# Block-quantised context product with residual, then a top-4 mixed-expert feed-forward

A Trainium2 kernel in raw Bass, and a series of changes to it. Each change is traced through the code, then its result is given.

The kernel walks `TILES` tiles of 128 rows, four per batch, with `eng.Fori` over all batches but the last and Python integers for the last one. For each tile the vector engine normalises and quantises `x`, the tensor engine multiplies it with the quantised context, and a second normalisation feeds routing, five gate/up pairs and a down projection whose fp16 operands are split into high and low parts. The scalar engine evacuates most transposes from PSUM, applies Silu and Exp, and issues the output DMAs; the pool engine does cross-partition maxima and powers; the sync engine issues the loads. Buffers such as `hs`, `hT` and `basis` (the same memory as `y`) are reused every tile, while `y_out` and `hid` have two slots chosen by `j % 2`. Every order between engines, and much of the order within one engine, comes from counting semaphores, most of whose awaited values are computed from the tile index.

## The inputs

The reference program's inputs, by name, type and shape:

~~~text
x: float32 [4, 512, 512]
ctx_2048: float32 [4, 512, 512]
L0_ffn_w_router: float32 [512, 128]
L0_ffn_w_gate: float32 [512, 2048]
L0_ffn_w_up: float32 [512, 2048]
L0_ffn_w_down: float32 [256, 512]
L0_ffn_amplitudes: float32 [128, 8, 2]
L0_ffn_expert_scale: float32 [128]
L0_ffn_shared_w_gate: float32 [512, 512]
L0_ffn_shared_w_up: float32 [512, 512]
L0_ffn_shared_w_down: float32 [512, 512]
~~~

## The kernel

This version passes the check below.

~~~python
from contextlib import ExitStack
import concourse.bass as bass
from concourse import mybir
ALU = mybir.AluOpType
ACT = mybir.ActivationFunctionType
AX = mybir.AxisListType
F32 = mybir.dt.float32
F16 = mybir.dt.float16
BF16 = mybir.dt.bfloat16
U32 = mybir.dt.uint32
I32 = mybir.dt.int32
ABSMAX = bass.bass_isa.ReduceOp.absmax
P = 128
EXPONENT = 0x7F800000
FP8_MAX = 448.0
FP8_TINY = 2.0 ** -6
ROUND = 1.5 * 2.0 ** 20
ACT_EPS = 1e-4
W_EPS = 1e-6
LN_EPS = 1e-5
TOP_EPS = 1e-8
LN_GAIN = 2.0 ** 10
TO_2_14 = 2.0 ** -14
SMALLEST = 1e-30
class Chain:
    def __init__(self, eng, sem, per_tile, t):
        self.eng, self.sem, self.per_tile, self.base, self.n = eng, sem, per_tile, per_tile * t, 0
    def did(self, instruction):
        instruction.then_inc(self.sem, 1)
        self.n += 1
    def sync(self, back=0):
        self.eng.wait_ge(self.sem, self.base + (self.n - back))
    def end(self):
        assert self.n == self.per_tile, (self.n, self.per_tile)
def settle(eng, passed):
    eng.sem_inc(passed, 1)
def wait_at(eng, sem, value):
    if not isinstance(value, int) or value > 0:
        eng.wait_ge(sem, value)
def build(nc, x, ctx, w_router, w_gate, w_up, w_down, amplitudes, expert_scale,
          s_gate, s_up, s_down, out):
    B, S, D = x.shape
    E = w_router.shape[1]
    I = w_down.shape[0]
    K = w_gate.shape[1] // I
    TOPK = 4
    KC = D // P
    NB = S // P
    TILES = B * NB
    CW = 512
    KPC = CW // I
    PAIRS = K // KPC
    IS = s_gate.shape[1]
    HW = I + IS
    HC = HW // P
    CHUNKS = 2 + 2 * (PAIRS + 1)
    DOWN = CHUNKS - 1
    assert IS == CW and D == CW and E == P and NB == 4
    STEPS = TILES // NB
    x_t = x.rearrange("b s d -> (b s) d")
    ctx_t = ctx.rearrange("b s d -> (b s) d")
    out_t = out.rearrange("b s d -> (b s) d")
    with ExitStack() as stack:
        def sb(name, shape, dt=F32):
            return stack.enter_context(nc.sbuf_tensor(name, shape, dt))
        def sem(name):
            return stack.enter_context(nc.semaphore(name))
        stage = sb("stage", [P, 3, HC * CW])
        wr = [sb(f"router_{h}", [P, KC, E], F16) for h in ("hi", "lo")]
        wgu = [sb(f"gate_up_{h}", [P, 2 * (PAIRS + 1), KC, CW], F16) for h in ("hi", "lo")]
        wd = [sb(f"down_{h}", [P, HC, D], F16) for h in ("hi", "lo")]
        w_max = sb("w_max", [P, CHUNKS])
        w_all = sb("w_all", [P, CHUNKS])
        w_tmp = sb("w_tmp", [P, CHUNKS])
        w_unscale = sb("w_unscale", [P, CHUNKS])
        w_scale = sb("w_scale", [P, CHUNKS])
        w_back = sb("w_back", [P, CHUNKS])
        ident32 = sb("ident32", [P, P])
        ident16 = sb("ident16", [P, P], F16)
        identb = sb("identb", [P, P], BF16)
        iota_i = sb("iota_i", [P, P], I32)
        iota = sb("iota", [P, P])
        minus_half = sb("minus_half", [P, 1])
        amp = sb("amp", [P, K, 2])
        amp_sq = sb("amp_sq", [P, K, 2])
        power = sb("power", [P, K])
        power_sum = sb("power_sum", [P, 2])
        escale = sb("escale", [P, 1])
        mix = sb("mix", [P, K])
        ctx_in = sb("ctx_in", [P, NB, D])
        ctx_max = sb("ctx_max", [P, KC])
        ctx_all = sb("ctx_all", [P, KC])
        ctx_safe = sb("ctx_safe", [P, KC])
        ctx_rec = sb("ctx_rec", [P, KC])
        ctx_mul = sb("ctx_mul", [P, KC])
        round_v = sb("round_v", [P, D])
        round_m = sb("round_m", [P, D])
        ctx_q = sb("ctx_q", [P, D], BF16)
        ctx_qT = sb("ctx_qT", [P, B, KC, S], BF16)
        ctx_scale = sb("ctx_scale", [P, TILES, KC])
        x_in = sb("x_in", [P, 2, D])
        stat = sb("stat", [P, 6])
        mv = sb("mv", [P, 2])
        var = sb("var", [P, 1])
        rstd = sb("rstd", [P, 1])
        y = sb("y", [P, D])
        x_max = sb("x_max", [P, KC])
        x_safe = sb("x_safe", [P, KC])
        x_rec = sb("x_rec", [P, KC])
        x_mul = sb("x_mul", [P, KC])
        x_scale = sb("x_scale", [P, KC])
        x_q = sb("x_q", [P, D], BF16)
        x_qT = sb("x_qT", [P, KC, P], BF16)
        both_scale = sb("both_scale", [P, NB, KC])
        x2 = sb("x2", [P, 2, D])
        stat2 = sb("stat2", [P, 6])
        mv2 = sb("mv2", [P, 2])
        var2 = sb("var2", [P, 1])
        rstd2 = sb("rstd2", [P, 1])
        gain2 = sb("gain2", [P, 1])
        y2 = sb("y2", [P, D])
        z = [sb(f"z_{h}", [P, D], F16) for h in ("hi", "lo")]
        zT = [sb(f"zT_{h}", [P, 2, KC, P], F16) for h in ("hi", "lo")]
        logit = sb("logit", [P, E])
        top8 = sb("top8", [P, 8])
        idx8 = sb("idx8", [P, 8], U32)
        idx = sb("idx", [P, TOPK])
        neg_max = sb("neg_max", [P, 1])
        prob = sb("prob", [P, E])
        prob_sum = sb("prob_sum", [P, 1])
        picked = [sb(f"picked{i}", [P, E]) for i in range(2)]
        weight = sb("weight", [P, E])
        weight_sum = sb("weight_sum", [P, 1])
        denom = sb("denom", [P, 1])
        inv_denom = sb("inv_denom", [P, 1])
        weightT = sb("weightT", [P, P])
        coef = sb("coef", [P, K])
        silu = sb("silu", [P, 2, CW])
        basis = y
        hid = sb("hid", [P, 2, HW])
        hid_max = sb("hid_max", [P, 1])
        hid_tmp = sb("hid_tmp", [P, 1])
        hid_unscale = sb("hid_unscale", [P, 1])
        hid_scale = sb("hid_scale", [P, 1])
        out_scale = sb("out_scale", [P, 1])
        hs = [sb(f"hs_{h}", [P, HW], F16) for h in ("hi", "lo")]
        hT = [sb(f"hT_{h}", [P, HC, P], F16) for h in ("hi", "lo")]
        y_out = sb("y_out", [P, 2, D])
        def bank(name):
            return stack.enter_context(nc.psum_tensor(name, [P, 512], F32))
        gate_ps = [bank("gate0"), bank("gate1")]
        up_ps = [bank("up0"), bank("up1")]
        turn_ps = [bank("turn0"), bank("turn1")]
        even_ps, odd_ps = bank("even"), bank("odd")
        turned = [t[:].bitcast(F16) for t in turn_ps]
        stage_in = [sem(f"stage_in{i}") for i in range(3)]
        small_in = sem("small_in")
        ctx_loaded = [sem(f"ctx_loaded{i}") for i in range(NB)]
        x_loaded = [sem(f"x_loaded{i}") for i in range(2)]
        made = sem("made")
        consts = sem("consts")
        passed_dve, passed_pool = sem("passed_dve"), sem("passed_pool")
        mix_step = sem("mix_step")
        w_maxed, w_reduced = sem("w_maxed"), sem("w_reduced")
        w_step, w_hi_done, w_ready = sem("w_step"), sem("w_hi_done"), sem("w_ready")
        ctx_maxed, ctx_reduced = sem("ctx_maxed"), sem("ctx_reduced")
        ctx_step, ctx_turned, ctx_kept = sem("ctx_step"), sem("ctx_turned"), sem("ctx_kept")
        stat_step, rstd_done = sem("stat_step"), sem("rstd_done")
        xq_step, x_turned, x_kept = sem("xq_step"), sem("x_turned"), sem("x_kept")
        att_full, att_step, both_done = sem("att_full"), sem("att_step"), sem("both_done")
        ln_step, rstd2_done = sem("ln_step"), sem("rstd2_done")
        z_hi_done, z_turned, z_kept = sem("z_hi_done"), sem("z_turned"), sem("z_kept")
        logit_full, top_step, exp_done = sem("logit_full"), sem("top_step"), sem("exp_done")
        weight_turned, weightT_kept = sem("weight_turned"), sem("weightT_kept")
        coef_full, coef_done = sem("coef_full"), sem("coef_done")
        gate_full, up_full, silu_done = sem("gate_full"), sem("up_full"), sem("silu_done")
        pair_read, mix_acc = sem("pair_read"), sem("mix_acc")
        hid_step, h_hi_done = sem("hid_step"), sem("h_hi_done")
        h_turned, h_kept = sem("h_turned"), sem("h_kept")
        down_full, down_read = sem("down_full"), sem("down_read")
        stored = [sem(f"stored{i}") for i in range(2)]
        CTX_STEPS, STAT_STEPS, XQ_STEPS, ATT_STEPS, LN_STEPS = 9, 3, 10, 16, 6
        TOP_STEPS, HID_STEPS, W_STEPS, MIX_STEPS, MIX_ACC = 12, 6, 4, 4, 8
        def use(t, p):
            return (PAIRS + 1) * t + (1 + p)
        def parity(j, p):
            return (j + 1 + p) % 2
        def chunk(p):
            return 1 + 2 * (p + 1)
        def by_batch(eng, step):
            with eng.Fori(0, STEPS - 1) as b:
                for j in range(NB):
                    step(b, j, False)
            for j in range(NB):
                step(STEPS - 1, j, True)
        def w_part(h, n):
            if n == 0:
                return wr[h][:].rearrange("p c w -> p (c w)")
            if n == DOWN:
                return wd[h][:].rearrange("p c w -> p (c w)")
            return wgu[h][:, n - 1].rearrange("p c w -> p (c w)")
        def w_staged(n):
            width = KC * E if n == 0 else HC * D if n == DOWN else KC * CW
            return stage[:, n % 3, 0:width]
        block = stack.enter_context(nc.Block())
        @block.sync
        def _(sp):
            def load_ctx(b, j):
                if not isinstance(b, int) or b > 0:
                    sp.wait_ge(ctx_step, CTX_STEPS * (b * NB + j - NB) + 5)
                sp.dma_start(ctx_in[:, j, :], ctx_t[bass.ds((b * NB + j) * P, P), :]
                             ).then_inc(ctx_loaded[j], 16)
            def load_x(t, j):
                if not isinstance(t, int) or t >= 2:
                    sp.wait_ge(att_step, ATT_STEPS * (t - 2) + NB)
                sp.dma_start(x_in[:, j % 2, :], x_t[bass.ds(t * P, P), :]).then_inc(x_loaded[j % 2], 16)
            def load_chunk(n):
                if n >= 3:
                    sp.wait_ge(w_ready, n - 2)
                slot = stage[:, n % 3, :]
                def put(dst0, src):
                    kc = src.shape[0] // P
                    w = src.shape[1]
                    sp.dma_start(slot[:, dst0:dst0 + kc * w].rearrange("p (c w) -> p c w", c=kc),
                                 src.rearrange("(c p) w -> p c w", p=P)).then_inc(stage_in[n % 3], 16)
                if n == 0:
                    put(0, w_router)
                elif n == DOWN:
                    put(0, w_down)
                    put(I // P * D, s_down)
                else:
                    src = (s_gate, s_up) if n <= 2 else (w_gate, w_up)
                    col = 0 if n <= 2 else (n - 3) // 2 * CW
                    put(0, src[(n - 1) % 2][:, col:col + CW])
            load_ctx(0, 0)
            load_x(0, 0)
            for j in range(1, NB):
                load_ctx(0, j)
            load_chunk(0)
            sp.dma_start(amp[:], amplitudes).then_inc(small_in, 16)
            sp.dma_start(escale[:], expert_scale.rearrange("(e o) -> e o", o=1)).then_inc(small_in, 16)
            load_chunk(1)
            load_chunk(2)
            load_x(1, 1)
            for n in range(3, CHUNKS):
                load_chunk(n)
            def step(b, j, last):
                if not last:
                    load_ctx(b + 1, j)
                if not last or j + 2 < NB:
                    load_x(b * NB + (j + 2), j)
            by_batch(sp, step)
        @block.gpsimd
        def _(pool):
            nc.gpsimd.memset(minus_half[:], -0.5).then_inc(made, 1)
            nc.gpsimd.iota(iota_i[:], [[1, P]], base=0, channel_multiplier=0).then_inc(made, 1)
            nc.gpsimd.memset(ident32[:], 0.0).then_inc(made, 1)
            pool.wait_ge(made, 3)
            nc.gpsimd.affine_select(out=ident32[:], in_=ident32[:], compare_op=ALU.not_equal, fill=1.0,
                                    base=0, pattern=[[-1, P]], channel_multiplier=1).then_inc(made, 1)
            def reduce_ctx(c):
                pool.wait_ge(ctx_maxed, c + 1)
                settle(pool, passed_pool)
                nc.gpsimd.partition_all_reduce(ctx_all[:], ctx_max[:], P, ABSMAX).then_inc(ctx_reduced, 1)
            def reduce_w(n):
                pool.wait_ge(w_maxed, n + 1)
                nc.gpsimd.partition_all_reduce(w_all[:, n:n + 1], w_max[:, n:n + 1], P, ABSMAX
                                               ).then_inc(w_reduced, 1)
            def rstd_of(t):
                pool.wait_ge(stat_step, STAT_STEPS * (t + 1))
                nc.gpsimd.tensor_tensor(rstd[:], var[:], minus_half[:], ALU.pow).then_inc(rstd_done, 1)
            def rstd2_of(t):
                pool.wait_ge(ln_step, LN_STEPS * t + 3)
                nc.gpsimd.tensor_tensor(rstd2[:], var2[:], minus_half[:], ALU.pow).then_inc(rstd2_done, 1)
            reduce_ctx(0)
            rstd_of(0)
            for c in range(1, NB):
                reduce_ctx(c)
            reduce_w(0)
            reduce_w(1)
            rstd2_of(0)
            for n in range(2, CHUNKS):
                reduce_w(n)
            def step(b, j, last):
                t = b * NB + (j + 1)
                if not last:
                    reduce_ctx((b + 1) * NB + j)
                if not last or j + 1 < NB:
                    rstd_of(t)
                    rstd2_of(t)
            by_batch(pool, step)
        @block.scalar
        def _(act):
            def split_w(n):
                act.wait_ge(w_step, W_STEPS * (n + 1))
                dst = w_part(0, n)
                nc.scalar.activation(dst, w_staged(n), ACT.Copy, scale=w_scale[:, n:n + 1]
                                     ).then_inc(w_hi_done, 1)
            def keep_ctx(b, j):
                act.wait_ge(ctx_turned, b * NB + (j + 1))
                nc.scalar.copy(ctx_qT[:, b, :, j * P:(j + 1) * P] if isinstance(b, int) else
                               ctx_qT[:, bass.ds(b, 1), :, j * P:(j + 1) * P].rearrange("p o c n -> p (o c) n"),
                               turned[0].bitcast(BF16)[:, 0:KC * P].rearrange("p (c n) -> p c n", c=KC)
                               ).then_inc(ctx_kept, 1)
            def keep_x(t):
                act.wait_ge(x_turned, t + 1)
                wait_at(act, att_full, KC * t)
                nc.scalar.copy(x_qT[:].rearrange("p c n -> p (c n)"), turned[1].bitcast(BF16)[:, 0:KC * P]
                               ).then_inc(x_kept, 1)
            def z_hi(t):
                act.wait_ge(ln_step, LN_STEPS * t + 5)
                wait_at(act, z_turned, 2 * t)
                nc.scalar.copy(z[0][:], y2[:]).then_inc(z_hi_done, 1)
            def keep_z(t, j):
                for h in range(2):
                    act.wait_ge(z_turned, 2 * t + (h + 1))
                    nc.scalar.copy(zT[h][:, j % 2].rearrange("p c n -> p (c n)"), turned[h][:, 0:KC * P]
                                   ).then_inc(z_kept, 1)
            def exps(t):
                act.wait_ge(top_step, TOP_STEPS * t + 5)
                nc.scalar.activation(prob[:], logit[:], ACT.Exp, bias=neg_max[:], accum_out=prob_sum[:]
                                     ).then_inc(exp_done, 1)
            def silus(t, j, p):
                k, par = use(t, p), parity(j, p)
                act.wait_ge(gate_full, k + 1)
                wait_at(act, pair_read, k)
                n = chunk(p)
                if isinstance(t, int) and t == 0:
                    act.wait_ge(w_step, W_STEPS * (n + 1))
                nc.scalar.activation(silu[:, par, :], gate_ps[par][:], ACT.Silu, scale=w_back[:, n:n + 1]
                                     ).then_inc(silu_done, 1)
            def h_hi(s, j):
                act.wait_ge(hid_step, HID_STEPS * s + 4)
                nc.scalar.activation(hs[0][:], hid[:, j % 2, :], ACT.Copy, scale=hid_scale[:]
                                     ).then_inc(h_hi_done, 1)
            def keep_h(s):
                for h in range(2):
                    act.wait_ge(h_turned, 2 * s + (h + 1))
                    nc.scalar.copy(hT[h][:].rearrange("p c n -> p (c n)"), turned[h][:, 0:HW]
                                   ).then_inc(h_kept, 1)
            def store(s, j):
                act.wait_ge(down_read, s + 2)
                act.dma_start(out_t[bass.ds(s * P, P), :], y_out[:, j % 2, :]).then_inc(stored[j % 2], 16)
            act.sem_inc(stored[0], 16)
            act.sem_inc(stored[1], 16)
            for c in range(NB):
                keep_ctx(0, c)
            keep_x(0)
            split_w(0)
            split_w(1)
            z_hi(0)
            keep_z(0, 0)
            split_w(2)
            exps(0)
            silus(0, 0, -1)
            for n in range(3, CHUNKS):
                split_w(n)
            def step(b, j, last):
                s, t = b * NB + j, b * NB + (j + 1)
                front = not last or j + 1 < NB
                silus(s, j, 0)
                silus(s, j, 1)
                if not last:
                    keep_ctx(b + 1, j)
                if front:
                    keep_x(t)
                silus(s, j, 2)
                if front:
                    z_hi(t)
                silus(s, j, 3)
                if front:
                    keep_z(t, j + 1)
                h_hi(s, j)
                if front:
                    exps(t)
                    silus(t, j + 1, -1)
                keep_h(s)
                store(s, j)
            by_batch(act, step)
            act.wait_ge(stored[0], 16 * (TILES // 2) + 16)
            act.wait_ge(stored[1], 16 * (TILES // 2) + 16)
        @block.tensor
        def _(pe):
            HI_LO = ((0, 0), (0, 1), (1, 0))
            def turn_ctx(c):
                pe.wait_ge(ctx_step, CTX_STEPS * (c + 1))
                wait_at(pe, ctx_kept, c)
                ps = turned[0].bitcast(BF16)
                for kc in range(KC):
                    mm = nc.tensor.transpose(ps[:, kc * P:(kc + 1) * P], ctx_q[:, kc * P:(kc + 1) * P], identb[:])
                mm.then_inc(ctx_turned, 1)
            def turn_x(t):
                pe.wait_ge(xq_step, XQ_STEPS * (t + 1))
                ps = turned[1].bitcast(BF16)
                for kc in range(KC):
                    mm = nc.tensor.transpose(ps[:, kc * P:(kc + 1) * P], x_q[:, kc * P:(kc + 1) * P], identb[:])
                mm.then_inc(x_turned, 1)
            def attend(t, b, kc):
                if kc == 0:
                    pe.wait_ge(x_kept, t + 1)
                    pe.wait_ge(ctx_kept, (b + 1) * NB)
                    wait_at(pe, down_read, t)
                elif kc == 1:
                    wait_at(pe, coef_done, t)
                else:
                    pe.wait_ge(att_step, ATT_STEPS * t + (kc - 1) * NB)
                ps = (even_ps, odd_ps)[kc % 2]
                rhs = (ctx_qT[:, b, kc, :] if isinstance(b, int) else
                       ctx_qT[:, bass.ds(b, 1), kc, :].rearrange("p o n -> p (o n)"))
                nc.tensor.matmul(ps[:], x_qT[:, kc, :], rhs, start=True, stop=True).then_inc(att_full, 1)
            def turn_z(t):
                for h in range(2):
                    if h == 0:
                        pe.wait_ge(z_hi_done, t + 1)
                        pe.wait_ge(ctx_kept, min(t + NB, TILES) if isinstance(t, int) else t + NB)
                    else:
                        pe.wait_ge(ln_step, LN_STEPS * (t + 1))
                    for kc in range(KC):
                        mm = nc.tensor.transpose(turned[h][:, kc * P:(kc + 1) * P],
                                                 z[h][:, kc * P:(kc + 1) * P], ident16[:])
                    mm.then_inc(z_turned, 1)
            def route(t, j):
                pe.wait_ge(z_kept, 2 * (t + 1))
                pe.wait_ge(w_ready, 1)
                pe.wait_ge(att_step, ATT_STEPS * (t + 1))
                n = 0
                for kc in range(KC):
                    for a, w in HI_LO:
                        mm = nc.tensor.matmul(odd_ps[:, 0:E], zT[a][:, j % 2, kc, :], wr[w][:, kc, :],
                                              start=(n == 0), stop=(n == 3 * KC - 1))
                        n += 1
                mm.then_inc(logit_full, 1)
            def pair(t, j, p, between={}):
                k, par, n = use(t, p), parity(j, p), chunk(p)
                wait_at(pe, pair_read, k)
                for i, (ps, full) in enumerate(((gate_ps[par], gate_full), (up_ps[par], up_full))):
                    pe.wait_ge(w_ready, n + i + 1)
                    m = 0
                    for kc in range(KC):
                        if kc % 2 == 0 and 2 * i + kc // 2 in between:
                            between[2 * i + kc // 2]()
                        for a, w in HI_LO:
                            mm = nc.tensor.matmul(ps[:], zT[a][:, j % 2, kc, :], wgu[w][:, n - 1 + i, kc, :],
                                                  start=(m == 0), stop=(m == 3 * KC - 1))
                            m += 1
                    mm.then_inc(full, 1)
            def turn_h(s):
                for h in range(2):
                    if h == 0:
                        pe.wait_ge(h_hi_done, s + 1)
                    else:
                        pe.wait_ge(hid_step, HID_STEPS * (s + 1))
                    for hc in range(HC):
                        mm = nc.tensor.transpose(turned[h][:, hc * P:(hc + 1) * P],
                                                 hs[h][:, hc * P:(hc + 1) * P], ident16[:])
                    mm.then_inc(h_turned, 1)
            def turn_weight(t):
                pe.wait_ge(top_step, TOP_STEPS * (t + 1) - 2)
                nc.tensor.transpose(odd_ps[:, 0:P], weight[:], ident32[:]).then_inc(weight_turned, 1)
            def coefs(t):
                pe.wait_ge(weightT_kept, t + 1)
                if isinstance(t, int) and t == 0:
                    pe.wait_ge(mix_step, MIX_STEPS)
                nc.tensor.matmul(odd_ps[:, 0:K], weightT[:], mix[:], start=True, stop=True
                                 ).then_inc(coef_full, 1)
            def down(s, between={}):
                pe.wait_ge(w_ready, CHUNKS)
                n = 0
                for a, w in ((0, 0), (0, 1), (1, 0)):
                    if (a, w) in between:
                        between[(a, w)]()
                    if w == 0:
                        pe.wait_ge(h_kept, 2 * s + (a + 1))
                    for hc in range(HC):
                        mm = nc.tensor.matmul(even_ps[:], hT[a][:, hc, :], wd[w][:, hc, :],
                                              start=(n == 0), stop=(n == 3 * HC - 1))
                        n += 1
                mm.then_inc(down_full, 1)
            pe.wait_ge(consts, 3)
            for c in range(NB):
                turn_ctx(c)
            turn_x(0)
            for kc in range(KC):
                attend(0, 0, kc)
            turn_z(0)
            route(0, 0)
            pair(0, 0, -1)
            turn_weight(0)
            coefs(0)
            def step(b, j, last):
                s, t = b * NB + j, b * NB + (j + 1)
                bt = b + 1 if j + 1 == NB else b
                front = not last or j + 1 < NB
                pair(s, j, 0)
                pair(s, j, 1, {} if last else {3: lambda: turn_ctx((b + 1) * NB + j)})
                def first_half():
                    attend(t, bt, 0)
                    attend(t, bt, 1)
                def second_half():
                    attend(t, bt, 2)
                    attend(t, bt, 3)
                pair(s, j, 2, {0: lambda: turn_x(t), 1: first_half, 3: second_half} if front else {})
                pair(s, j, 3, {3: lambda: turn_z(t)} if front else {})
                if front:
                    route(t, j + 1)
                    pair(t, j + 1, -1, {3: lambda: turn_h(s)})
                    pe.wait_ge(att_step, ATT_STEPS * (t + 1))
                    down(s, {(0, 1): lambda: turn_weight(t), (1, 0): lambda: coefs(t)})
                else:
                    turn_h(s)
                    down(s)
            by_batch(pe, step)
        @block.vector
        def _(dve):
            dve.sem_inc(pair_read, 1)
            dve.sem_inc(down_read, 1)
            def quantise(ch, src, mul, q, before_q, scratch_free):
                v, m = round_v, round_m
                scratch_free()
                c4 = lambda a: a.rearrange("p (c n) -> p c n", c=KC)
                ch.did(nc.vector.tensor_tensor(c4(v[:]), c4(src), mul[:].unsqueeze(2).to_broadcast([P, KC, P]),
                                               ALU.mult))
                ch.sync()
                ch.did(nc.vector.tensor_scalar(m[:].bitcast(U32), v[:].bitcast(U32), EXPONENT, None,
                                               ALU.bitwise_and))
                ch.sync()
                ch.did(nc.vector.tensor_scalar(m[:], m[:], FP8_TINY, ROUND, ALU.max, ALU.mult))
                ch.sync()
                ch.did(nc.vector.tensor_tensor(v[:], v[:], m[:], ALU.add))
                ch.sync()
                before_q()
                ch.did(nc.vector.tensor_tensor(q[:], v[:], m[:], ALU.subtract))
            def max_ctx(b, j):
                dve.wait_ge(ctx_loaded[j], 16 * (b + 1))
                nc.vector.tensor_reduce(ctx_max[:], ctx_in[:, j, :].rearrange("p (c n) -> p c n", c=KC),
                                        AX.X, ALU.max, apply_absolute_value=True).then_inc(ctx_maxed, 1)
            def quant_ctx(b, j, scratch_free):
                c = b * NB + j
                ch = Chain(dve, ctx_step, CTX_STEPS, c)
                dve.wait_ge(ctx_reduced, c + 1)
                ch.did(nc.vector.tensor_scalar(ctx_safe[:], ctx_all[:], W_EPS, None, ALU.max))
                ch.sync()
                ch.did(nc.vector.reciprocal(ctx_rec[:], ctx_safe[:]))
                ch.did(nc.vector.tensor_scalar(ctx_scale[:, bass.ds(c, 1), :].rearrange("p o c -> p (o c)"),
                                               ctx_safe[:], 1.0 / FP8_MAX, None, ALU.mult))
                ch.sync(1)
                ch.did(nc.vector.tensor_scalar(ctx_mul[:], ctx_rec[:], FP8_MAX, None, ALU.mult))
                ch.sync()
                quantise(ch, ctx_in[:, j, :], ctx_mul, ctx_q,
                         lambda: wait_at(dve, ctx_turned, c),
                         scratch_free)
                ch.end()
            def stats(t, j):
                ch = Chain(dve, stat_step, STAT_STEPS, t)
                dve.wait_ge(x_loaded[j % 2], 16 * ((t - j % 2) // 2 + 1) if isinstance(t, int) else
                            (t - j % 2) * 8 + 16)
                ch.did(nc.vector.bn_stats(stat[:], x_in[:, j % 2, :]))
                ch.sync()
                settle(dve, passed_dve)
                ch.did(nc.vector.bn_aggr(mv[:], stat[:]))
                ch.sync()
                ch.did(nc.vector.tensor_scalar(var[:], mv[:, 1:2], LN_EPS, None, ALU.add))
                ch.end()
            def quant_x(t, j, scratch_free):
                ch = Chain(dve, xq_step, XQ_STEPS, t)
                wait_at(dve, mix_acc, MIX_ACC * (t - 1) + KPC if not isinstance(t, int) or t else 0)
                dve.wait_ge(rstd_done, t + 1)
                ch.did(nc.vector.tensor_scalar(y[:], x_in[:, j % 2, :], mv[:, 0:1], rstd[:],
                                               ALU.subtract, ALU.mult))
                ch.sync()
                ch.did(nc.vector.tensor_reduce(x_max[:], y[:].rearrange("p (c n) -> p c n", c=KC),
                                               AX.X, ALU.max, apply_absolute_value=True))
                ch.sync()
                ch.did(nc.vector.tensor_scalar(x_safe[:], x_max[:], ACT_EPS, None, ALU.max))
                ch.sync()
                ch.did(nc.vector.reciprocal(x_rec[:], x_safe[:]))
                ch.sync()
                ch.did(nc.vector.tensor_scalar(x_mul[:], x_rec[:], FP8_MAX, None, ALU.mult))
                ch.sync()
                quantise(ch, y[:], x_mul, x_q, lambda: wait_at(dve, x_turned, t), scratch_free)
                ch.end()
            def attention(t, j, b):
                dve.wait_ge(xq_step, XQ_STEPS * t + 3)
                dve.wait_ge(ctx_step, CTX_STEPS * (b + 1) * NB)
                nc.vector.tensor_scalar(x_scale[:], x_safe[:], 1.0 / FP8_MAX, None, ALU.mult
                                        ).then_inc(both_done, 1)
                dve.wait_ge(both_done, 2 * t + 1)
                nc.vector.tensor_tensor(both_scale[:], ctx_scale[:, bass.ds(b * NB, NB), :],
                                        x_scale[:].unsqueeze(1).to_broadcast([P, NB, KC]), ALU.mult
                                        ).then_inc(both_done, 1)
                dve.wait_ge(both_done, 2 * t + 2)
                ch = Chain(dve, att_step, ATT_STEPS, t)
                for kc in range(KC):
                    dve.wait_ge(att_full, KC * t + (kc + 1))
                    ps = (even_ps, odd_ps)[kc % 2]
                    for nb in range(NB):
                        cols = slice(nb * P, (nb + 1) * P)
                        prev = x_in[:, j % 2, cols] if kc == 0 else x2[:, j % 2, cols]
                        if kc > 0:
                            ch.sync(NB - 1)
                        ch.did(nc.vector.scalar_tensor_tensor(x2[:, j % 2, cols], ps[:, cols],
                                                              both_scale[:, nb, kc:kc + 1], prev,
                                                              ALU.mult, ALU.add))
                ch.end()
            def norm2(t, j):
                ch = Chain(dve, ln_step, LN_STEPS, t)
                dve.wait_ge(att_step, ATT_STEPS * (t + 1))
                ch.did(nc.vector.bn_stats(stat2[:], x2[:, j % 2, :]))
                ch.sync()
                settle(dve, passed_dve)
                ch.did(nc.vector.bn_aggr(mv2[:], stat2[:]))
                ch.sync()
                ch.did(nc.vector.tensor_scalar(var2[:], mv2[:, 1:2], LN_EPS, None, ALU.add))
                dve.wait_ge(rstd2_done, t + 1)
                ch.did(nc.vector.tensor_scalar(gain2[:], rstd2[:], LN_GAIN, None, ALU.mult))
                ch.sync()
                ch.did(nc.vector.tensor_scalar(y2[:], x2[:, j % 2, :], mv2[:, 0:1], gain2[:],
                                               ALU.subtract, ALU.mult))
                dve.wait_ge(z_hi_done, t + 1)
                wait_at(dve, z_turned, 2 * t)
                ch.did(nc.vector.tensor_tensor(z[1][:], y2[:], z[0][:], ALU.subtract))
                ch.end()
            def top(t):
                ch = Chain(dve, top_step, TOP_STEPS, t)
                dve.wait_ge(logit_full, t + 1)
                ch.did(nc.vector.tensor_scalar(logit[:], odd_ps[:, 0:E], w_back[:, 0:1], None, ALU.mult))
                ch.sync()
                settle(dve, passed_dve)
                ch.did(nc.vector.max(top8[:], logit[:]))
                ch.sync()
                settle(dve, passed_dve)
                ch.did(nc.vector.max_index(idx8[:], top8[:], logit[:]))
                ch.sync()
                ch.did(nc.vector.tensor_copy(idx[:], idx8[:, 0:TOPK]))
                ch.did(nc.vector.tensor_scalar(neg_max[:], top8[:, 0:1], -1.0, None, ALU.mult))
                ch.sync(1)
                ch.did(nc.vector.tensor_scalar(picked[0][:], iota[:], idx[:, 0:1], None, ALU.is_equal))
                for i in range(1, TOPK):
                    ch.sync()
                    ch.did(nc.vector.scalar_tensor_tensor(picked[i % 2][:], iota[:], idx[:, i:i + 1],
                                                          picked[(i - 1) % 2][:], ALU.is_equal, ALU.add))
                ch.sync()
                dve.wait_ge(exp_done, t + 1)
                ch.did(nc.vector.scalar_tensor_tensor(weight[:], picked[(TOPK - 1) % 2][:], 1.0, prob[:],
                                                      ALU.mult, ALU.mult, accum_out=weight_sum[:]))
                ch.sync()
                ch.did(nc.vector.scalar_tensor_tensor(denom[:], prob_sum[:], TOP_EPS, weight_sum[:],
                                                      ALU.mult, ALU.add))
                ch.sync()
                ch.did(nc.vector.reciprocal(inv_denom[:], denom[:]))
                ch.end()
            def coefficients(t):
                dve.wait_ge(weight_turned, t + 1)
                nc.vector.tensor_copy(weightT[:], odd_ps[:, 0:P]).then_inc(weightT_kept, 1)
                dve.wait_ge(coef_full, t + 1)
                dve.wait_ge(top_step, TOP_STEPS * (t + 1))
                nc.vector.tensor_scalar(coef[:], odd_ps[:, 0:K], inv_denom[:], None, ALU.mult
                                        ).then_inc(coef_done, 1)
            def combine(t, j, p, front=False):
                k, par, n = use(t, p), parity(j, p), chunk(p) + 1
                dve.wait_ge(up_full, k + 1)
                dve.wait_ge(silu_done, k + 1)
                dst = hid[:, j % 2, I:HW] if p < 0 else basis[:]
                if p > 0:
                    dve.wait_ge(mix_acc, MIX_ACC * t + KPC * p)
                if p == 1 and front:
                    dve.wait_ge(xq_step, XQ_STEPS * (t + 2))
                nc.vector.scalar_tensor_tensor(dst, up_ps[par][:], w_back[:, n:n + 1], silu[:, par, :],
                                               ALU.mult, ALU.mult).then_inc(pair_read, 1)
                if p < 0:
                    return
                dve.wait_ge(pair_read, k + 2)
                dve.wait_ge(coef_done, t + 1)
                mixed = hid[:, j % 2, 0:I]
                for i in range(KPC):
                    kk = p * KPC + i
                    part = basis[:, i * I:(i + 1) * I]
                    if kk == 0:
                        ins = nc.vector.tensor_scalar(mixed, part, coef[:, 0:1], None, ALU.mult)
                    else:
                        dve.wait_ge(mix_acc, MIX_ACC * t + kk)
                        ins = nc.vector.scalar_tensor_tensor(mixed, part, coef[:, kk:kk + 1], mixed,
                                                             ALU.mult, ALU.add)
                    ins.then_inc(mix_acc, 1)
            def split_h(s, j):
                ch = Chain(dve, hid_step, HID_STEPS, s)
                dve.wait_ge(mix_acc, MIX_ACC * (s + 1))
                dve.wait_ge(pair_read, use(s, 3) + 2)
                ch.did(nc.vector.tensor_reduce(hid_max[:], hid[:, j % 2, :], AX.X, ALU.max,
                                               apply_absolute_value=True))
                ch.sync()
                ch.did(nc.vector.tensor_scalar(hid_tmp[:], hid_max[:], SMALLEST, TO_2_14, ALU.max, ALU.mult))
                ch.sync()
                ch.did(nc.vector.tensor_scalar(hid_unscale[:].bitcast(U32), hid_tmp[:].bitcast(U32),
                                               EXPONENT, None, ALU.bitwise_and))
                ch.sync()
                ch.did(nc.vector.reciprocal(hid_scale[:], hid_unscale[:]))
                ch.did(nc.vector.tensor_tensor(out_scale[:], hid_unscale[:], w_unscale[:, DOWN:DOWN + 1], ALU.mult))
                dve.wait_ge(h_hi_done, s + 1)
                ch.did(nc.vector.scalar_tensor_tensor(hs[1][:], hid[:, j % 2, :], hid_scale[:], hs[0][:],
                                                      ALU.mult, ALU.subtract))
                ch.end()
            def finish(s, j):
                dve.wait_ge(down_full, s + 1)
                dve.wait_ge(stored[j % 2], (s - j % 2) * 8 + 16)
                nc.vector.scalar_tensor_tensor(y_out[:, j % 2, :], even_ps[:], out_scale[:], x2[:, j % 2, :],
                                               ALU.mult, ALU.add).then_inc(down_read, 1)
            def max_w(n):
                dve.wait_ge(stage_in[n % 3], 16 * (n // 3 + 1) + (16 if n == DOWN else 0))
                nc.vector.tensor_reduce(w_max[:, n:n + 1], w_staged(n), AX.X, ALU.max,
                                        apply_absolute_value=True).then_inc(w_maxed, 1)
            def scale_w(n):
                ch = Chain(dve, w_step, W_STEPS, n)
                one = slice(n, n + 1)
                dve.wait_ge(w_reduced, n + 1)
                ch.did(nc.vector.tensor_scalar(w_tmp[:, one], w_all[:, one], SMALLEST, TO_2_14,
                                               ALU.max, ALU.mult))
                ch.sync()
                ch.did(nc.vector.tensor_scalar(w_unscale[:, one].bitcast(U32), w_tmp[:, one].bitcast(U32),
                                               EXPONENT, None, ALU.bitwise_and))
                ch.sync()
                ch.did(nc.vector.reciprocal(w_scale[:, one], w_unscale[:, one]))
                ch.did(nc.vector.tensor_scalar(w_back[:, one], w_unscale[:, one], 1.0 / LN_GAIN, None, ALU.mult))
                ch.end()
            def lo_w(n):
                dve.wait_ge(w_hi_done, n + 1)
                dve.wait_ge(w_step, W_STEPS * (n + 1))
                nc.vector.scalar_tensor_tensor(w_part(1, n), w_staged(n), w_scale[:, n:n + 1], w_part(0, n),
                                               ALU.mult, ALU.subtract).then_inc(w_ready, 1)
            def mixes():
                ch = Chain(dve, mix_step, MIX_STEPS, 0)
                dve.wait_ge(small_in, 32)
                nc.vector.tensor_tensor(amp_sq[:], amp[:], amp[:], ALU.mult).then_inc(mix_step, 1)
                ch.n += 1
                ch.sync()
                ch.did(nc.vector.tensor_tensor(power[:], amp_sq[:, :, 0], amp_sq[:, :, 1], ALU.add))
                ch.sync()
                ch.did(nc.vector.tensor_reduce(power_sum[:, 0:1], power[:], AX.X, ALU.add))
                ch.sync()
                nc.vector.tensor_scalar(power_sum[:, 0:1], power_sum[:, 0:1], TOP_EPS, None, ALU.add
                                        ).then_inc(consts, 1)
                dve.wait_ge(consts, 4)
                nc.vector.reciprocal(power_sum[:, 1:2], power_sum[:, 0:1]).then_inc(consts, 1)
                dve.wait_ge(consts, 5)
                ch.did(nc.vector.tensor_scalar(mix[:], power[:], power_sum[:, 1:2], escale[:],
                                               ALU.mult, ALU.mult))
                ch.end()
            dve.wait_ge(made, 4)
            nc.vector.tensor_copy(identb[:], ident32[:]).then_inc(consts, 1)
            nc.vector.tensor_copy(ident16[:], ident32[:]).then_inc(consts, 1)
            nc.vector.tensor_copy(iota[:], iota_i[:]).then_inc(consts, 1)
            max_ctx(0, 0)
            stats(0, 0)
            quant_ctx(0, 0, lambda: None)
            for j in range(1, NB):
                max_ctx(0, j)
                quant_ctx(0, j, lambda: dve.wait_ge(ctx_step, CTX_STEPS * j))
            quant_x(0, 0, lambda: dve.wait_ge(ctx_step, CTX_STEPS * NB))
            dve.wait_ge(consts, 3)
            mixes()
            max_w(0)
            max_w(1)
            scale_w(0)
            lo_w(0)
            attention(0, 0, 0)
            scale_w(1)
            norm2(0, 0)
            lo_w(1)
            max_w(2)
            scale_w(2)
            max_w(3)
            lo_w(2)
            top(0)
            combine(0, 0, -1)
            coefficients(0)
            for n in range(3, CHUNKS):
                scale_w(n)
                if n + 1 < CHUNKS:
                    max_w(n + 1)
                lo_w(n)
            def step(b, j, last):
                s, t = b * NB + j, b * NB + (j + 1)
                bt = b + 1 if j + 1 == NB else b
                front = not last or j + 1 < NB
                if not last:
                    max_ctx(b + 1, j)
                if front:
                    stats(t, j + 1)
                if not last:
                    quant_ctx(b + 1, j, lambda: dve.wait_ge(xq_step, XQ_STEPS * (s + 1)))
                combine(s, j, 0)
                if front:
                    quant_x(t, j + 1, (lambda: dve.wait_ge(xq_step, XQ_STEPS * t)) if last else
                            (lambda: dve.wait_ge(ctx_step, CTX_STEPS * (t + NB))))
                combine(s, j, 1, front)
                if front:
                    attention(t, j + 1, bt)
                combine(s, j, 2)
                if front:
                    norm2(t, j + 1)
                combine(s, j, 3)
                split_h(s, j)
                if front:
                    top(t)
                    combine(t, j + 1, -1)
                    coefficients(t)
                finish(s, j)
            by_batch(dve, step)
_INS = ["x", "ctx_2048", "L0_ffn_w_router", "L0_ffn_w_gate", "L0_ffn_w_up", "L0_ffn_w_down",
        "L0_ffn_amplitudes", "L0_ffn_expert_scale", "L0_ffn_shared_w_gate", "L0_ffn_shared_w_up",
        "L0_ffn_shared_w_down"]
def kernel(**inputs):
    import numpy as _np
    import concourse.bacc as _bacc
    from concourse import mybir as _mybir
    from concourse.bass_utils import run_bass_kernel_spmd as _run
    nc = _bacc.Bacc("TRN2", target_bir_lowering=False, num_devices=1)
    arrays, args = {}, []
    for name in _INS:
        a = _np.ascontiguousarray(inputs[name])
        arrays[f"in_{name}"] = a
        args.append(nc.dram_tensor(f"in_{name}", a.shape, _mybir.dt.from_np(a.dtype), kind="ExternalInput").ap())
    x = inputs["x"]
    args.append(nc.dram_tensor("out_0", x.shape, _mybir.dt.float32, kind="ExternalOutput").ap())
    build(nc, *args)
    r = _run(nc, [arrays], core_ids=[0])
    return r.results[0]["out_0"]
~~~

## The check

Each version is built for the chip and then run in the instruction-level simulator with its race detector on. The run must end, and the outputs must be finite and agree with the reference within bounds. A version can fail by a data race (a PSUM bank conflict among them), a semaphore race, a deadlock, NaN or inf, wrong values, a read of memory that it has not written, or a refusal by the build. The simulator fills memory that was never written with NaN and refuses most reads of bytes that still belong to an earlier tile.

## Change 1, to the kernel above

~~~diff
--- before.py
+++ after.py
@@ -331,11 +331,13 @@
                                      ).then_inc(silu_done, 1)
             def h_hi(s, j):
                 act.wait_ge(hid_step, HID_STEPS * s + 4)
+                wait_at(act, h_turned, 2 * s)
                 nc.scalar.activation(hs[0][:], hid[:, j % 2, :], ACT.Copy, scale=hid_scale[:]
                                      ).then_inc(h_hi_done, 1)
             def keep_h(s):
                 for h in range(2):
                     act.wait_ge(h_turned, 2 * s + (h + 1))
+                    wait_at(act, down_full, s)
                     nc.scalar.copy(hT[h][:].rearrange("p c n -> p (c n)"), turned[h][:, 0:HW]
                                    ).then_inc(h_kept, 1)
             def store(s, j):
@@ -377,8 +379,8 @@
                 keep_h(s)
                 store(s, j)
             by_batch(act, step)
-            act.wait_ge(stored[0], 16 * (TILES // 2) + 16)
-            act.wait_ge(stored[1], 16 * (TILES // 2) + 16)
+            act.wait_ge(stored[0], 16 * (TILES // 2))
+            act.wait_ge(stored[1], 16 * (TILES // 2))
         @block.tensor
         def _(pe):
             HI_LO = ((0, 0), (0, 1), (1, 0))
@@ -661,8 +663,8 @@
                 dve.wait_ge(up_full, k + 1)
                 dve.wait_ge(silu_done, k + 1)
                 dst = hid[:, j % 2, I:HW] if p < 0 else basis[:]
-                if p > 0:
-                    dve.wait_ge(mix_acc, MIX_ACC * t + KPC * p)
+                if p >= 0:
+                    wait_at(dve, mix_acc, MIX_ACC * t + KPC * p)
                 if p == 1 and front:
                     dve.wait_ge(xq_step, XQ_STEPS * (t + 2))
                 nc.vector.scalar_tensor_tensor(dst, up_ps[par][:], w_back[:, n:n + 1], silu[:, par, :],
@@ -697,14 +699,18 @@
                 ch.did(nc.vector.reciprocal(hid_scale[:], hid_unscale[:]))
                 ch.did(nc.vector.tensor_tensor(out_scale[:], hid_unscale[:], w_unscale[:, DOWN:DOWN + 1], ALU.mult))
                 dve.wait_ge(h_hi_done, s + 1)
+                wait_at(dve, h_turned, 2 * s)
                 ch.did(nc.vector.scalar_tensor_tensor(hs[1][:], hid[:, j % 2, :], hid_scale[:], hs[0][:],
                                                       ALU.mult, ALU.subtract))
                 ch.end()
             def finish(s, j):
                 dve.wait_ge(down_full, s + 1)
-                dve.wait_ge(stored[j % 2], (s - j % 2) * 8 + 16)
+                if not isinstance(s, int) or s >= 2:
+                    dve.wait_ge(stored[j % 2], stores_before(s, j))
                 nc.vector.scalar_tensor_tensor(y_out[:, j % 2, :], even_ps[:], out_scale[:], x2[:, j % 2, :],
                                                ALU.mult, ALU.add).then_inc(down_read, 1)
+            def stores_before(s, j):
+                return (s - j % 2) // 2 * 16 if isinstance(s, int) else (s - j % 2) * 8
             def max_w(n):
                 dve.wait_ge(stage_in[n % 3], 16 * (n // 3 + 1) + (16 if n == DOWN else 0))
                 nc.vector.tensor_reduce(w_max[:, n:n + 1], w_staged(n), AX.X, ALU.max,
~~~

The change adds waits on `h_turned`, `down_full` and, at p = 0, `mix_acc`, and lowers by 16 the `stored` values awaited in `finish` and at the end of the scalar stream. Two things are to be checked: whether `finish` writes a `y_out` slot only after that slot's previous store has completed, and whether the closing `stored` waits are met only once each slot's last store has landed.

`act.sem_inc(stored[0], 16)` is still printed, so the semaphore of slot 0 stands at 16 before any store, and the store of tile 0 carries it from 16 to 32. In `finish`, `stores_before(s, j)` amounts to 8 * (s - j % 2). At tile 2, the next user of slot 0, that is 16, which `sem_inc` alone supplies. The scalar queue has issued the DMA of tile 0 by then, but the page "DMA: Bandwidth & Descriptors" of the Trainium skill makes the full completion increment the evidence that a transfer is done. The wait passes without it, and `finish` writes `y_out[:, 0, :]` unordered with the DMA's read of the same bytes.

The closing waits hold a second fault. With `TILES // 2` stores per slot, `stored` ends at 16 * (TILES // 2) + 16, and the awaited 16 * (TILES // 2) is reached one store early. Those lines follow `by_batch`, whereas the conflict in `finish` arises at tile 2, so the data race on `y_out` is met first.

Verdict: it fails with a data race.

Result: the version failed with a data race.

~~~text
RaceCondition: Single-core race (core 0)
WRITE(y_out) without proper synchronization with prior op READ(y_out) that updates stored0 to 32, but this WRITE only waited on stored0 >= 0. The prior op is SDMA packets on HWDGE queue of Activation (qActDynamicHW) engines 0,1,2,3,4,5,6,7,8,9,10,11,12,13,14,15 (#0 on engine 0).
Prior Instruction I-522 : ACT DMACopy out=[dt.float32@out_0_set:R[Activation_tmp_520][[512, 128], [1, 512]], R64[Activation_bcreg1_lo:Activation_bcreg1_hi]] in=[dt.float32@y_out_set:[[1024, 128], [1, 512]], R64[Activation_bcreg1_lo:Activation_bcreg1_hi]] queue=qActDynamicHW mode=Copy oob_is_err=True cce_op=AluOpType.bypass single_packet=False ant_dge_precooked=True  update:S[stored0]+=16
[cut]
~~~

## Change 2, to the kernel above

~~~diff
--- before.py
+++ after.py
@@ -661,8 +661,8 @@
                 dve.wait_ge(up_full, k + 1)
                 dve.wait_ge(silu_done, k + 1)
                 dst = hid[:, j % 2, I:HW] if p < 0 else basis[:]
-                if p > 0:
-                    dve.wait_ge(mix_acc, MIX_ACC * t + KPC * p)
+                if p >= 0:
+                    wait_at(dve, mix_acc, MIX_ACC * t + KPC * p)
                 if p == 1 and front:
                     dve.wait_ge(xq_step, XQ_STEPS * (t + 2))
                 nc.vector.scalar_tensor_tensor(dst, up_ps[par][:], w_back[:, n:n + 1], silu[:, par, :],
~~~

The change makes `combine` wait on `mix_acc` at p = 0 as well as at later pairs, skipping the wait when the awaited value is the constant 0. Two things are to be checked: whether `mix_acc` reaches `MIX_ACC * t` through vector instructions issued before that wait, and whether every earlier access to `basis`, which is also `y`, has finished before the p = 0 write.

Each pair p from 0 to 3 issues KPC = 2 mixing instructions, each with `ins.then_inc(mix_acc, 1)`, so a tile adds 8 and tiles 0 to t - 1 add 8 * t. All of them stand earlier in the vector stream than pair 0 of tile t, and `split_h` of tile t - 1 has already awaited `MIX_ACC * (s + 1)`, which is 8 * t. The added wait asks for a count already reached; in the loop form tile 0 asks for 0.

Besides the pair writes of `combine` itself, which the mixing instructions await through `pair_read`, `basis` has two kinds of earlier user. The mixing instructions of tile t - 1 read it, and the count 8 * t includes the completion of the last of them. `quant_x` of tile t uses it as `y` one step earlier; pair 1 of tile t - 1 then awaits `XQ_STEPS * (t + 2)`, which for that tile is 10 * (t + 1), all ten steps. For tile 0, `attention(0, 0, 0)` awaits `att_full`, whose matmul follows `x_kept`, `x_turned` and `pe.wait_ge(xq_step, XQ_STEPS * (t + 1))`. Both users have finished before the p = 0 write.

Verdict: it passes the check.

Result: the version passed the check.

## Change 3, to the kernel above

This one passes the check and is taken as given; a later change starts from it.

~~~diff
--- before.py
+++ after.py
@@ -331,18 +331,18 @@
                                      ).then_inc(silu_done, 1)
             def h_hi(s, j):
                 act.wait_ge(hid_step, HID_STEPS * s + 4)
+                wait_at(act, h_turned, 2 * s)
                 nc.scalar.activation(hs[0][:], hid[:, j % 2, :], ACT.Copy, scale=hid_scale[:]
                                      ).then_inc(h_hi_done, 1)
             def keep_h(s):
                 for h in range(2):
                     act.wait_ge(h_turned, 2 * s + (h + 1))
+                    wait_at(act, down_full, s)
                     nc.scalar.copy(hT[h][:].rearrange("p c n -> p (c n)"), turned[h][:, 0:HW]
                                    ).then_inc(h_kept, 1)
             def store(s, j):
                 act.wait_ge(down_read, s + 2)
                 act.dma_start(out_t[bass.ds(s * P, P), :], y_out[:, j % 2, :]).then_inc(stored[j % 2], 16)
-            act.sem_inc(stored[0], 16)
-            act.sem_inc(stored[1], 16)
             for c in range(NB):
                 keep_ctx(0, c)
             keep_x(0)
@@ -377,8 +377,8 @@
                 keep_h(s)
                 store(s, j)
             by_batch(act, step)
-            act.wait_ge(stored[0], 16 * (TILES // 2) + 16)
-            act.wait_ge(stored[1], 16 * (TILES // 2) + 16)
+            act.wait_ge(stored[0], 16 * (TILES // 2))
+            act.wait_ge(stored[1], 16 * (TILES // 2))
         @block.tensor
         def _(pe):
             HI_LO = ((0, 0), (0, 1), (1, 0))
@@ -697,14 +697,18 @@
                 ch.did(nc.vector.reciprocal(hid_scale[:], hid_unscale[:]))
                 ch.did(nc.vector.tensor_tensor(out_scale[:], hid_unscale[:], w_unscale[:, DOWN:DOWN + 1], ALU.mult))
                 dve.wait_ge(h_hi_done, s + 1)
+                wait_at(dve, h_turned, 2 * s)
                 ch.did(nc.vector.scalar_tensor_tensor(hs[1][:], hid[:, j % 2, :], hid_scale[:], hs[0][:],
                                                       ALU.mult, ALU.subtract))
                 ch.end()
             def finish(s, j):
                 dve.wait_ge(down_full, s + 1)
-                dve.wait_ge(stored[j % 2], (s - j % 2) * 8 + 16)
+                if not isinstance(s, int) or s >= 2:
+                    dve.wait_ge(stored[j % 2], stores_before(s, j))
                 nc.vector.scalar_tensor_tensor(y_out[:, j % 2, :], even_ps[:], out_scale[:], x2[:, j % 2, :],
                                                ALU.mult, ALU.add).then_inc(down_read, 1)
+            def stores_before(s, j):
+                return (s - j % 2) // 2 * 16 if isinstance(s, int) else (s - j % 2) * 8
             def max_w(n):
                 dve.wait_ge(stage_in[n % 3], 16 * (n // 3 + 1) + (16 if n == DOWN else 0))
                 nc.vector.tensor_reduce(w_max[:, n:n + 1], w_staged(n), AX.X, ALU.max,
~~~

## Change 4, on top of change 3

This one passes the check and is taken as given; some later changes start from it.

~~~diff
--- before.py
+++ after.py
@@ -661,8 +661,8 @@
                 dve.wait_ge(up_full, k + 1)
                 dve.wait_ge(silu_done, k + 1)
                 dst = hid[:, j % 2, I:HW] if p < 0 else basis[:]
-                if p > 0:
-                    dve.wait_ge(mix_acc, MIX_ACC * t + KPC * p)
+                if p >= 0:
+                    wait_at(dve, mix_acc, MIX_ACC * t + KPC * p)
                 if p == 1 and front:
                     dve.wait_ge(xq_step, XQ_STEPS * (t + 2))
                 nc.vector.scalar_tensor_tensor(dst, up_ps[par][:], w_back[:, n:n + 1], silu[:, par, :],
~~~

## Change 5, on top of change 4

~~~diff
--- before.py
+++ after.py
@@ -331,7 +331,6 @@
                                      ).then_inc(silu_done, 1)
             def h_hi(s, j):
                 act.wait_ge(hid_step, HID_STEPS * s + 4)
-                wait_at(act, h_turned, 2 * s)
                 nc.scalar.activation(hs[0][:], hid[:, j % 2, :], ACT.Copy, scale=hid_scale[:]
                                      ).then_inc(h_hi_done, 1)
             def keep_h(s):
~~~

The change removes from `h_hi` the wait on `h_turned` that preceded the write of `hs[0]`. Two things are to be checked: whether the scalar stream's `h_turned` waits in `keep_h` for the previous tile order that tile's transposes of `hs[0]` before the new write, and whether `split_h` finishes reading the previous tile's `hs[0]` before `h_hi` overwrites it.

`turn_h` raises `h_turned` twice per tile: on the last of HC transposes of `hs[0]`, then on the last of HC transposes of `hs[1]`. In the scalar stream `keep_h(s - 1)` stands before `h_hi(s)` and awaits 2 * s - 1 and then 2 * s. The page "TensorE: Matmul & The Clock Gate" of the Trainium skill says that a transpose is a matmul and that matmuls complete in program order, so 2 * s - 1 covers every transpose of the previous tile's `hs[0]`. The activation that rewrites `hs[0]` is issued after that wait has passed. Tile 0 has no earlier transposes.

The sixth step of `split_h(s - 1)` reads `hs[0]` to form `hs[1]`. `turn_h(s - 1)` awaits `HID_STEPS * (s + 1)`, for that tile 6 * s, before it transposes `hs[1]`; thus `h_turned` at 2 * s shows the sixth step complete. `h_hi(s)` also awaits `hid_step` at 6 * s + 4, a count past 6 * s. Both readers of the old `hs[0]` have finished when the new one is written.

Verdict: it passes the check.

Result: the version passed the check.

## Change 6, on top of change 4

~~~diff
--- before.py
+++ after.py
@@ -337,7 +337,6 @@
             def keep_h(s):
                 for h in range(2):
                     act.wait_ge(h_turned, 2 * s + (h + 1))
-                    wait_at(act, down_full, s)
                     nc.scalar.copy(hT[h][:].rearrange("p c n -> p (c n)"), turned[h][:, 0:HW]
                                    ).then_inc(h_kept, 1)
             def store(s, j):
~~~

The change removes from `keep_h` the wait on `down_full` that preceded the copies into `hT`. Two things are to be checked: whether the `down_read` wait in the previous tile's `store` orders that tile's `down` matmuls before both copies into `hT`, and whether `down_read`, with its initial increment on the vector engine, reaches `s + 2` only after `finish` of tile `s`.

The scalar stream runs `store(s - 1, j)` at the end of one step and `keep_h(s)` in the next. That store awaits `act.wait_ge(down_read, s + 2)`, which for tile s - 1 is s + 1. `finish(s - 1)` raises `down_read` only after `dve.wait_ge(down_full, s + 1)`, for that tile s. `down_full` is attached to the last of the 3 * HC matmuls in `down(s - 1)`, and matmuls complete in program order, so every read of `hT[0]` and `hT[1]` is over. Both copies in `keep_h(s)` come behind this wait on the scalar queue; tile 0 has no earlier reader.

`down_read` gets 1 from `dve.sem_inc(down_read, 1)` at the head of the vector stream and 1 from each `finish`, which the vector queue executes in tile order. After `finish` of tiles 0 to s the value is 1 + (s + 1) = s + 2, and with only tiles 0 to s - 1 finished it is s + 1. The count s + 2 therefore needs `finish` of tile s, and the reuse of `hT` stays ordered.

Verdict: it passes the check.

Result: the version passed the check.

## Change 7, to the kernel above

~~~diff
--- before.py
+++ after.py
@@ -697,14 +697,18 @@
                 ch.did(nc.vector.reciprocal(hid_scale[:], hid_unscale[:]))
                 ch.did(nc.vector.tensor_tensor(out_scale[:], hid_unscale[:], w_unscale[:, DOWN:DOWN + 1], ALU.mult))
                 dve.wait_ge(h_hi_done, s + 1)
+                wait_at(dve, h_turned, 2 * s)
                 ch.did(nc.vector.scalar_tensor_tensor(hs[1][:], hid[:, j % 2, :], hid_scale[:], hs[0][:],
                                                       ALU.mult, ALU.subtract))
                 ch.end()
             def finish(s, j):
                 dve.wait_ge(down_full, s + 1)
-                dve.wait_ge(stored[j % 2], (s - j % 2) * 8 + 16)
+                if not isinstance(s, int) or s >= 2:
+                    dve.wait_ge(stored[j % 2], stores_before(s, j))
                 nc.vector.scalar_tensor_tensor(y_out[:, j % 2, :], even_ps[:], out_scale[:], x2[:, j % 2, :],
                                                ALU.mult, ALU.add).then_inc(down_read, 1)
+            def stores_before(s, j):
+                return (s - j % 2) // 2 * 16 if isinstance(s, int) else (s - j % 2) * 8
             def max_w(n):
                 dve.wait_ge(stage_in[n % 3], 16 * (n // 3 + 1) + (16 if n == DOWN else 0))
                 nc.vector.tensor_reduce(w_max[:, n:n + 1], w_staged(n), AX.X, ALU.max,
~~~

The change adds a wait on `h_turned` in `split_h` and makes `finish` await the `stored` value given by `stores_before`, with no such wait for a constant `s` below 2. Two things are to be checked: whether that value, given every increment `stored` receives, means the previous store from the same `y_out` slot has completed, and whether `h_turned` reaches `2 * s` without needing this tile's `hs[1]`.

The scalar stream still opens with `act.sem_inc(stored[0], 16)` and `act.sem_inc(stored[1], 16)`, so after m stores a slot's semaphore holds 16 + 16 * m. `stores_before(s, j)` returns 16 * m, where m is the number of earlier stores from the slot. At tile 2, m is 1 and `finish` awaits 16, a value present before any store. The store of tile 0 is issued by then, but issue is not completion: the page "DMA: Bandwidth & Descriptors" of the Trainium skill ties completion to the DMA's own full increment, which here is the step from 16 to 32. `finish` writes `y_out[:, 0, :]` with no order against that DMA's read. Slot 1 meets the same shortfall at tile 3.

The `h_turned` wait holds. `turn_h(s - 1)` brings the count to 2 * s from `hs` of tile s - 1. `split_h(s)` has just awaited `h_hi_done` at s + 1, and `h_hi(s)` follows `keep_h(s - 1)`, which awaited 2 * s. The data race on `y_out` decides.

Verdict: it fails with a data race.

Result: the version failed with a data race.

~~~text
RaceCondition: Single-core race (core 0)
WRITE(y_out) without proper synchronization with prior op READ(y_out) that updates stored0 to 32, but this WRITE only waited on stored0 >= 0. The prior op is SDMA packets on HWDGE queue of Activation (qActDynamicHW) engines 0,1,2,3,4,5,6,7,8,9,10,11,12,13,14,15 (#0 on engine 0).
Prior Instruction I-519 : ACT DMACopy out=[dt.float32@out_0_set:R[Activation_tmp_517][[512, 128], [1, 512]], R64[Activation_bcreg1_lo:Activation_bcreg1_hi]] in=[dt.float32@y_out_set:[[1024, 128], [1, 512]], R64[Activation_bcreg1_lo:Activation_bcreg1_hi]] queue=qActDynamicHW mode=Copy oob_is_err=True cce_op=AluOpType.bypass single_packet=False ant_dge_precooked=True  update:S[stored0]+=16
[cut]
~~~
